# A change to a kernel

A Trainium2 kernel in raw Bass. Each change is traced through the code before it is run; then its result is given, and at the end why.

## The inputs

From the reference program:

~~~python
kernel_name = 'mk_gps_d1_gnn_r8_3b8bc5'
~~~

The reference program's inputs, by name, type and shape:

~~~text
x: float32 [1250, 512]
src: int32 [20000]
dst: int32 [20000]
edge_type_2: int32 [20000]
L0_gnn_basis1: float32 [30, 512, 512]
L0_gnn_att1: float32 [2, 30]
L0_gnn_gate_w1: float32 [2, 512, 1]
L0_gnn_root1: float32 [512, 512]
L0_gnn_bias1: float32 [512]
L0_gnn_basis2: float32 [30, 512, 512]
L0_gnn_att2: float32 [2, 30]
L0_gnn_gate_w2: float32 [2, 512, 1]
L0_gnn_root2: float32 [512, 512]
L0_gnn_bias2: float32 [512]
L0_mix_ln1_g: float32 [2, 512]
L0_mix_ln1_b: float32 [2, 512]
L0_mix_ln2_g: float32 [2, 512]
L0_mix_ln2_b: float32 [2, 512]
L0_mix_Wq: float32 [2, 512, 512]
L0_mix_bq: float32 [2, 512]
L0_mix_Wk: float32 [2, 512, 512]
L0_mix_bk: float32 [2, 512]
L0_mix_Wv: float32 [2, 512, 512]
L0_mix_bv: float32 [2, 512]
L0_mix_Wo: float32 [2, 512, 512]
L0_mix_bo: float32 [2, 512]
L0_mix_proj: float32 [2, 256, 64]
L0_mix_W1: float32 [2, 512, 2048]
L0_mix_b1: float32 [2, 2048]
L0_mix_W2: float32 [2, 2048, 512]
L0_mix_b2: float32 [2, 512]
L0_ffn_Wq: float32 [512, 1024]
L0_ffn_bq: float32 [1024]
L0_ffn_keys: float32 [8, 2, 256, 64]
L0_ffn_w_down: float32 [65536, 512]
L0_ffn_w_up: float32 [65536, 512]
~~~

## The kernel

This version passes the check below. Parts that the changes do not touch are left out, as marked.

~~~python
from contextlib import ExitStack
import concourse.bass as bass
from concourse import mybir
F32 = mybir.dt.float32
I32 = mybir.dt.int32
U32 = mybir.dt.uint32
ALU = mybir.AluOpType
ACT = mybir.ActivationFunctionType
AX = mybir.AxisListType.X
ds = bass.ds
NODES, DIM, EDGES = 1250, 512, 20000
P = 125
TILES = NODES // P
PAIRS = TILES // 2
PT = 2 * P
KC = DIM // 128
BASES, RELS = 30, 2
HEADS, HD, FEATS = 8, 64, 256
HID = 4 * DIM
HC = HID // 128
HH = HC // 2
GROUPS = EDGES // P
CELLS = RELS * NODES * NODES
COLT = RELS * TILES
NORM = HD ** -0.25
EPS_K = 1e-4
EPS_LN = 1e-5
PKH, NKEYS, TOPK, HALF = 8, 256, 8, 64
SLOTS = PKH * TOPK
RING = 16
ROUNDS = SLOTS // RING
DRING = 8
HOLD = 8
MAGIC = float(0x5F3759DF)
def build(nc, a, out):
    with ExitStack() as ctx:
        def sb(name, shape, dt=F32):
            return ctx.enter_context(nc.sbuf_tensor(name, shape, dt))
        def sem(name):
            return ctx.enter_context(nc.semaphore(name))
        def dram(name, shape, dt=F32):
            return nc.dram_tensor(name, shape, dt, kind="Internal").ap()
        adj = dram("adj", [CELLS + 128, 1])
        cells_t = dram("cells_t", [GROUPS, P])
        xn_d = dram("xn_d", [NODES, DIM])
        res_d = dram("res_d", [NODES, DIM])
        adj_zero = adj[0:CELLS, :].rearrange("(z p f w) o -> z p f (w o)", z=5, p=P, f=4)
        adj_2d = adj[0:CELLS, :].rearrange("(k r) o -> k (r o)", r=NODES)
        def tok(ap):
            return ap.rearrange("(t p) d -> p t d", p=P)
        h = sb("h", [P, TILES, DIM])
        ident = sb("ident", [128, 128])
        ones = sb("ones", [HEADS, P])
        zeros = sb("zeros", [128, 128])
        headsel = sb("headsel", [128, KC, HEADS])
        att_b = sb("att_b", [128, 2, RELS * BASES])
        wreg = sb("wreg", [128, 4, 4 * DIM])
        projbd = sb("projbd", [128, 2 * FEATS])
        biasb = sb("biasb", [P, 2, DIM])
        cols = sb("cols", [128, 64])
        big = sb("big", [128, 20480])
        qv = sb("qv", [128, 10200])
        stage = sb("stage", [128, 5120])
        ctx_flat = sb("ctx_flat", [128, 2 * HEADS * (HD + 1)])
        ctx_sb = ctx_flat[:, :].rearrange("p (u d) -> p u d", u=2 * HEADS)
        st6 = sb("st6", [P, TILES, 6])
        mv = sb("mv", [P, TILES, 2])
        rs = sb("rs", [P, 4, TILES])
        small = sb("small", [P, 408])
        psum = [ctx.enter_context(nc.psum_tensor(f"bank{i}", [128, 512], F32)) for i in range(8)]
        def view(region, at, shape, parts=128):
            n = 1
            for s in shape:
                n *= s
            v = region[0:parts, at:at + n]
            if len(shape) == 2:
                v = v.rearrange("p (a b) -> p a b", a=shape[0])
            if len(shape) == 3:
                v = v.rearrange("p (a b c) -> p a b c", a=shape[0], b=shape[1])
            return v
# ... lines 81 to 118 left out
        slabs = [region[0:P, 0:5000].rearrange("p (s c r) -> p s c r", s=2, c=COLT) for region in (wflat, qv)]
# ... lines 120 to 160 left out
        s_const = sem("constants_made")
        s_edge = sem("edges_loaded")
        s_cell = sem("cells_step")
        s_cellp = sem("cells_transposed")
        s_cellsb = sem("cells_t_copied")
        s_cellw = sem("cells_t_written")
        s_cellb = sem("cells_broadcast")
        s_code = sem("edge_code_made")
        s_idx = sem("edge_index_made")
        s_adjz = sem("adjacency_zeroed")
        s_stg = sem("group_index_staged")
        s_adj = sem("group_added")
        s_ln = sem("ln0_step")
        s_xnw = sem("xn_written")
        s_att = sem("att_loaded")
        block = ctx.enter_context(nc.Block())
        cellb = big[0:P, :].rearrange("p (c w) -> p c w", c=PAIRS)
        CHUNK = GROUPS // PAIRS
        e_raw = qv[0:P, 5000:5480].bitcast(I32).rearrange("p (s g) -> p s g", s=3)
        e_f = view(qv, 5480, [3, GROUPS], P)
        cell_ts = view(qv, 5960, [2, P])
        cell, code, flag, trash = (view(ctx_flat, 256 + GROUPS * n, [GROUPS], P) for n in range(4))
        wmask = view(ctx_flat, 256 + 4 * GROUPS, [P], P)
        zbuf = wflat[0:P, 6144:6144 + CELLS // (20 * P)]
        e_idx = sb("e_idx", [P, GROUPS], I32)
        e_cnt = sb("e_cnt", [P, GROUPS])
        g_idx = sb("g_idx", [P, 1], I32)
        g_cnt = sb("g_cnt", [P, 1])
        tick = sb("tick", [1, 12 + 2 + 4 * SLOTS // HOLD])
        holds = [0, 0]
        def hold_dve():
            holds[0] = (holds[0] + 1) % 12
            nc.vector.memset(tick[:, holds[0]:holds[0] + 1], 0.0)
        def hold_pool():
            holds[1] += 1
            return nc.gpsimd.tensor_tensor(tick[:, 11 + holds[1]:12 + holds[1]], ones[0:1, 0:1], ones[0:1, 0:1], ALU.add)
        def rsqrt(dve, s, n, src, c0, w, row=0):
            v, y, t = (rs[:, k, c0:c0 + w] for k in (1, row, 2))
            yi, vi = y.bitcast(I32), v.bitcast(I32)
            nc.vector.tensor_scalar(v, src, EPS_LN, None, ALU.add).then_inc(s, 1)
            dve.wait_ge(s, n + 1)
            nc.vector.tensor_scalar(yi, vi, -0.5, MAGIC, ALU.mult, ALU.add).then_inc(s, 1)
            n += 2
            for _ in range(4):
                dve.wait_ge(s, n)
                nc.vector.tensor_tensor(t, y, y, ALU.mult).then_inc(s, 1)
                dve.wait_ge(s, n + 1)
                nc.vector.tensor_tensor(t, t, v, ALU.mult).then_inc(s, 1)
                dve.wait_ge(s, n + 2)
                nc.vector.tensor_scalar(t, t, -0.5, 1.5, ALU.mult, ALU.add).then_inc(s, 1)
                dve.wait_ge(s, n + 3)
                nc.vector.tensor_tensor(y, y, t, ALU.mult).then_inc(s, 1)
                n += 4
            return n
        RSQ = 18
        LN0_DONE = 3 * TILES + RSQ
        def setup_pool():
# ... lines 218 to 222 left out
            nc.gpsimd.memset(zbuf, 0.0).then_inc(s_const, 1)
            nc.gpsimd.iota(trash.bitcast(I32), pattern=[[0, GROUPS]], base=CELLS, channel_multiplier=1).then_inc(s_const, 1)
            nc.gpsimd.wait_ge(s_const, 7)
            nc.gpsimd.affine_select(out=ident[:, :], in_=ident[:, :], compare_op=ALU.not_equal, fill=1.0, base=0,
# ... lines 227 to 233 left out
        CONSTS = 9 + 2 * KC
        def adjacency_pool(pool):
            pool.wait_ge(s_idx, 4)
            pool.wait_ge(s_adjz, 5 * 16)
            def add_group(g):
                nc.gpsimd.tensor_copy(g_idx[:, :], e_idx[:, ds(g, 1)]).then_inc(s_stg, 1)
                nc.gpsimd.tensor_copy(g_cnt[:, :], e_cnt[:, ds(g, 1)]).then_inc(s_stg, 1)
                pool.wait_ge(s_stg, g * 2 + 2)
                hold_pool()
                nc.gpsimd.indirect_dma_start(
                    out=adj, out_offset=bass.IndirectOffsetOnAxis(ap=g_idx[:, :], axis=0), in_=g_cnt[:, :],
                    in_offset=None, bounds_check=CELLS + 127, oob_is_err=True, compute_op=ALU.add).then_inc(s_adj, 16)
            add_group(0)
            with pool.Fori(1, GROUPS) as g:
                pool.wait_ge(s_adj, g * 16)
                add_group(g)
        def setup_sp(sp):
# ... lines 251 to 255 left out
            attn_loads_sp(sp, 0)
            sp.wait_ge(s_cellsb, 2)
            sp.dma_start(cells_t[0:128, :], cell_ts[:, 0, :]).then_inc(s_cellw, 16)
            sp.dma_start(cells_t[128:GROUPS, :], cell_ts[0:GROUPS - 128, 1, :]).then_inc(s_cellw, 16)
            sp.wait_ge(s_cellw, 32)
            sp.dma_start(cellb[:, :, 0:CHUNK * P], cells_t.rearrange("g p -> (g p)").partition_broadcast(P).rearrange("q (c w) -> q c w", c=PAIRS)).then_inc(s_cellb, 16)
            sp.wait_ge(s_ln, LN0_DONE)
            sp.dma_start(tok(xn_d), h[:, :, :]).then_inc(s_xnw, 16)
            sp.wait_ge(s_const, 7)
            for n in range(5):
                sp.dma_start(adj_zero[n], zbuf.unsqueeze(1).to_broadcast([P, 4, CELLS // (20 * P)])).then_inc(s_adjz, 16)
            sp.wait_ge(s_adjz, 5 * 16)
            wo_load_sp(sp, 0)
        def setup_dve(dve):
            dve.wait_ge(s_edge, 48)
            nc.vector.tensor_copy(e_f, e_raw).then_inc(s_cell, 1)
            dve.wait_ge(s_cell, 1)
            nc.vector.tensor_scalar(e_f[:, 2, :], e_f[:, 2, :], 0.0, float(NODES), ALU.not_equal, ALU.mult).then_inc(s_cell, 1)
            dve.wait_ge(s_cell, 2)
            nc.vector.tensor_tensor(e_f[:, 2, :], e_f[:, 2, :], e_f[:, 1, :], ALU.add).then_inc(s_cell, 1)
            dve.wait_ge(s_cell, 3)
            nc.vector.scalar_tensor_tensor(cell, e_f[:, 2, :], float(NODES), e_f[:, 0, :], ALU.mult, ALU.add).then_inc(s_cell, 1)
            dve.wait_ge(s_cellp, 1)
            nc.vector.tensor_copy(cell_ts[:, 0, :], psum[0][:, 0:P]).then_inc(s_cellsb, 1)
            nc.vector.tensor_copy(cell_ts[0:GROUPS - 128, 1, :], psum[0][0:GROUPS - 128, 128:128 + P]).then_inc(s_cellsb, 1)
            dve.wait_ge(s_xin, 16)
            for t in range(TILES):
                nc.vector.bn_stats(st6[:, t, :], h[:, t, :]).then_inc(s_ln, 1)
            dve.wait_ge(s_ln, TILES)
            for t in range(TILES):
                nc.vector.bn_aggr(mv[:, t, :], st6[:, t, :]).then_inc(s_ln, 1)
            dve.wait_ge(s_ln, 2 * TILES)
            rsqrt(dve, s_ln, 2 * TILES, mv[:, :, 1], 0, TILES)
            dve.wait_ge(s_ln, 2 * TILES + RSQ)
            for t in range(TILES):
                nc.vector.tensor_scalar(h[:, t, :], h[:, t, :], mv[:, t, 0:1], rs[:, 0, t:t + 1], ALU.subtract, ALU.mult).then_inc(s_ln, 1)
        def merge_dve(dve, i, first, count):
            dve.wait_ge(s_cellb, 16)
            for n in range(first, first + count):
                part = big[0:P, ds(i * 4096 + P * n, P)]
                nc.vector.scalar_tensor_tensor(part, part, cell[:, ds(i * CHUNK + n, 1)], wmask,
                                               ALU.is_equal, ALU.mult, accum_out=code[:, ds(i * CHUNK + n, 1)]).then_inc(s_code, 1)
        def edge_index_dve(dve):
            dve.wait_ge(s_code, GROUPS)
            nc.vector.tensor_copy(e_cnt[:, :], code).then_inc(s_idx, 1)
            nc.vector.tensor_scalar(flag, code, 256.0, None, ALU.is_ge).then_inc(s_cell, 1)
            nc.vector.tensor_copy(trash, trash.bitcast(I32)).then_inc(s_cell, 1)
            dve.wait_ge(s_cell, 6)
            nc.vector.tensor_tensor(trash, trash, cell, ALU.subtract).then_inc(s_idx, 1)
            dve.wait_ge(s_idx, 2)
            nc.vector.tensor_tensor(trash, trash, flag, ALU.mult).then_inc(s_idx, 1)
            dve.wait_ge(s_idx, 3)
            nc.vector.tensor_tensor(e_idx[:, :], trash, cell, ALU.add).then_inc(s_idx, 1)
        def setup_pe(pe):
            pe.wait_ge(s_const, CONSTS)
            pe.wait_ge(s_cell, 4)
            nc.tensor.transpose(psum[0][:, 0:P], cell[:, 0:128], ident[0:P, 0:P])
            nc.tensor.transpose(psum[0][0:GROUPS - 128, 128:128 + P], cell[:, 128:GROUPS], ident[0:P, 0:P]).then_inc(s_cellp, 1)
        ADDS = dict(w=13 * 16, pj=32, pjT=1, pjS=4, v1=1, stat=2 * TILES + RSQ, z=TILES, yT_pe=KC * PAIRS, yT=KC * PAIRS, q_pe=KC * PAIRS,
                    sq=2 * KC * PAIRS, k=KC * PAIRS, k_pe=KC * PAIRS, v_pe=TILES, v=TILES, dg_pe=PAIRS, dg=PAIRS,
                    kd_pe=4 * TILES, kmx=4 * TILES, kd=4 * TILES, gmx=5, gmx_pe=2, ksub=TILES, kx=TILES, kf=TILES, ctx_pe=TILES, cT=4, cT_pe=1, ctx=4,
                    qs=PAIRS, qd_pe=4 * TILES, qm=4 * TILES, qn=4 * TILES, qx=4 * TILES, qT_pe=4 * TILES, qT=4 * TILES, o_pe=TILES,
                    rd=2 * TILES, o=2 * TILES, oT_pe=TILES, oT=TILES, at_pe=TILES, hat=2 * TILES, mw=48, ln2=2 * TILES + RSQ,
                    z2=TILES, y2_pe=KC * PAIRS, y2=KC * PAIRS, f1_pe=HC * PAIRS, f1=HC * PAIRS, f2_pe=TILES, hf=2 * TILES)
        m = {name: sem("mix_" + name) for name in ADDS}
        s_comb = sem("bases_added")
        s_comb0 = sem("relation_sums_zeroed")
        s_basis = [sem(f"basis_ring_{n}") for n in range(4)]
        proj_st = ctx_flat[:, 0:256].rearrange("p (k d) -> p k d", k=2)
        W_LOADS = 12 * 16
        BLOCKS = 2 * BASES // PAIRS
        BRING = 4
        def sq1(ap):
            return ap.rearrange("p a b -> p (a b)")
        def wo_load_sp(sp, l):
            sp.wait_ge(m["w"], l * ADDS["w"] + W_LOADS)
            sp.dma_start(wreg[:, 3, :].rearrange("p (k n) -> p k n", k=KC), a["L0_mix_Wo"][l].rearrange("(k p) n -> p k n", p=128)).then_inc(m["w"], 16)
        def attn_loads_sp(sp, l):
            for n, name in enumerate(("Wq", "Wk", "Wv")):
                sp.dma_start(wreg[:, n, :].rearrange("p (k n) -> p k n", k=KC),
                             a["L0_mix_" + name][l].rearrange("(k p) n -> p k n", p=128)).then_inc(m["w"], 16)
            for c, name in ((c_g1, "ln1_g"), (c_b1, "ln1_b"), (c_g2, "ln2_g"), (c_b2, "ln2_b"), (c_bq, "bq"), (c_bk, "bk"), (c_h1, "b1")):
                sp.dma_start(c, a["L0_mix_" + name][l].rearrange("(k p) -> p k", p=128), allow_slow_non_contiguous=True).then_inc(m["w"], 16)
            for b, name in ((b_v, "bv"), (b_o, "bo")):
                sp.dma_start(b, a["L0_mix_" + name][l].partition_broadcast(P)).then_inc(m["w"], 16)
            for s in range(2):
                sp.dma_start(proj_st[:, :, 64 * s:64 * s + 64], a["L0_mix_proj"][l].rearrange("(k p) d -> p k d", p=128)).then_inc(m["pj"], 16)
        def mlp_loads_sp(sp, l):
            sp.wait_ge(m["ctx"], l * ADDS["ctx"] + 4)
            sp.dma_start(w1_sb, a["L0_mix_W1"][l].rearrange("(k p) n -> p k n", p=128)).then_inc(m["mw"], 16)
            sp.dma_start(w2_sb, a["L0_mix_W2"][l].rearrange("(k p) n -> p k n", p=128)).then_inc(m["mw"], 16)
            sp.dma_start(b_2, a["L0_mix_b2"][l].partition_broadcast(P)).then_inc(m["mw"], 16)
        def bases_sp(sp, l=0):
            sp.wait_ge(m["hat"], 2 + 2 * TILES)
            sp.sem_inc(s_comb, 2 * BRING)
            with sp.Fori(0, PAIRS) as i:
                for n in range(BLOCKS):
                    gl, b = n // (BLOCKS // 2), n % (BLOCKS // 2)
                    sp.wait_ge(s_comb, i * (2 * BLOCKS) + 2 * n + 2)
                    sp.dma_start(wreg[:, n % BRING, :].rearrange("p (k n) -> p k n", k=KC),
                                 a[f"L0_gnn_basis{gl + 1}"][ds(i * (BLOCKS // 2) + b, 1), :, :].rearrange("o (k p) n -> p (o k) n", p=128)
                                 ).then_inc(s_basis[n % BRING], 16)
        KD_BANKS = (6, 7, 4, 5)
        def ln1_dve(dve, l):
            n = l * ADDS["stat"]
            for t in range(TILES):
                nc.vector.bn_stats(st6[:, t, :], h[:, t, :]).then_inc(m["stat"], 1)
            dve.wait_ge(m["stat"], n + TILES)
            for t in range(TILES):
                nc.vector.bn_aggr(mv[:, t, :], st6[:, t, :]).then_inc(m["stat"], 1)
            dve.wait_ge(m["stat"], n + 2 * TILES)
            n = rsqrt(dve, m["stat"], n + 2 * TILES, mv[:, :, 1], 0, TILES)
            dve.wait_ge(m["stat"], n)
        def subtract_k(dve, l, t):
            kt = kdash[:, ds(t, 1), :].rearrange("p o (h m) -> p (o h) m", h=HEADS)
            nc.vector.tensor_tensor(kt, kt, sq1(kshift[:, ds(t, 1), :]).unsqueeze(2).to_broadcast([P, HEADS, FEATS]), ALU.subtract).then_inc(m["ksub"], 1)
        def attn1_dve(dve, l):
            dve.wait_ge(m["pjT"], l * ADDS["pjT"] + 1)
            for s in range(2):
                rows = slice(64 * s, 64 * s + 64)
                nc.vector.memset(projbd[rows, FEATS * (1 - s):FEATS * (2 - s)], 0.0).then_inc(m["pjS"], 1)
                nc.vector.tensor_scalar(projbd[rows, FEATS * s:FEATS * s + FEATS], psum[7][rows, 0:FEATS], NORM, None,
                                        ALU.mult).then_inc(m["pjS"], 1)
            if l == 1:
                dve.wait_ge(g_sem[1]["z"], 4 + 2 * TILES)
# ... lines 381 to 391 left out
            def norm1(i):
                dve.wait_ge(m["yT_pe"], l * ADDS["yT_pe"] + i * KC + KC)
                for j in range(2):
                    nc.vector.tensor_scalar(zst[:, j, :], sq1(h[:, ds(i * 2 + j, 1), :]), mv[:, ds(i * 2 + j, 1), 0:1].rearrange("p a b -> p (a b)"),
                                            rs[:, 0, ds(i * 2 + j, 1)], ALU.subtract, ALU.mult).then_inc(m["z"], 1)
            def pair(i, last):
                for c in range(KC):
                    dve.wait_ge(m["k_pe"], l * ADDS["k_pe"] + i * KC + c + 1)
                    nc.vector.tensor_scalar(k_t[:, c, :], psum[4 + c % 2][:, 0:PT], c_bk[:, c:c + 1], None, ALU.add).then_inc(m["k"], 1)
                    if l == 0:
                        merge_dve(dve, i, c * CHUNK // KC, CHUNK // KC)
                for j in range(2):
                    dve.wait_ge(m["v_pe"], l * ADDS["v_pe"] + i * 2 + j + 1)
                    nc.vector.tensor_tensor(v_aug[:, ds(i * 2 + j, 1), :, 0:HD].rearrange("p o h d -> p (o h) d"),
                                            psum[6 + j][0:P, :].rearrange("p (h d) -> p h d", h=HEADS),
                                            b_v.rearrange("p (h d) -> p h d", h=HEADS), ALU.add).then_inc(m["v"], 1)
                if not last:
                    norm1(i + 1)
                dve.wait_ge(m["dg_pe"], l * ADDS["dg_pe"] + i + 1)
                nc.vector.tensor_scalar(diag[:, ds(i * 2, 2), :, :].rearrange("p t s h -> p (t s h)"), psum[0][0:P, 0:32],
                                        0.5 * NORM * NORM, None, ALU.mult).then_inc(m["dg"], 1)
                for n in range(8):
                    j, c = n // 4, n % 4
# ... lines 415 to 425 left out
            dve.wait_ge(m["gmx"], l * ADDS["gmx"] + 2)
            nc.vector.tensor_scalar(kmax_d, ident[0:HEADS, 0:HEADS], kmax_t, None, ALU.mult).then_inc(m["gmx"], 1)
            dve.wait_ge(m["gmx_pe"], l * ADDS["gmx_pe"] + 2)
            nc.vector.tensor_copy(kmax_all, psum[1][0:P, 0:HEADS]).then_inc(m["gmx"], 1)
            dve.wait_ge(m["gmx"], l * ADDS["gmx"] + 4)
            dve.wait_ge(m["dg"], l * ADDS["dg"] + PAIRS)
            nc.vector.tensor_tensor(kshift, diag[:, :, 1, :], kmax_all.unsqueeze(1).to_broadcast([P, TILES, HEADS]), ALU.add).then_inc(m["gmx"], 1)
            dve.wait_ge(m["gmx"], l * ADDS["gmx"] + 5)
            dve.wait_ge(m["kd"], l * ADDS["kd"] + 4 + 4 * TILES)
# ... lines 435 to 454 left out
            def turn(i):
                pe.wait_ge(m["z"], l * ADDS["z"] + i * 2 + 2)
                pe.wait_ge(m["dg"], l * ADDS["dg"] + i + 1)
                for c in range(KC):
                    for j in range(2):
                        mm = nc.tensor.transpose(psum[c // 2][:, 256 * (c % 2) + P * j:256 * (c % 2) + P * j + P],
                                                 zst[:, j, 128 * c:128 * c + 128], ident[0:P, 0:P])
                    mm.then_inc(m["yT_pe"], 1)
# ... lines 463 to 508 left out
        def attn1_act(act, l):
            act.wait_ge(m["w"], l * ADDS["w"] + W_LOADS)
            def scale(i):
                for c in range(KC):
                    act.wait_ge(m["yT_pe"], l * ADDS["yT_pe"] + i * KC + 2 * (c // 2) + 2 + KC)
                    nc.scalar.activation(y_t[:, c, :], psum[c // 2][:, 256 * (c % 2):256 * (c % 2) + PT], ACT.Identity,
                                         bias=c_b1[:, c:c + 1], scale=c_g1[:, c:c + 1]).then_inc(m["yT"], 1)
            def pair(i, last):
                for c in range(KC):
                    act.wait_ge(m["q_pe"], l * ADDS["q_pe"] + i * KC + c + 1)
                    nc.scalar.activation(q_t[:, c, ds(i * PT, PT)], psum[2 + c % 2][:, 0:PT], ACT.Identity,
                                         bias=c_bq[:, c:c + 1])
                    nc.scalar.activation(sq[:, 0, c, :], psum[2 + c % 2][:, 0:PT], ACT.Square, bias=c_bq[:, c:c + 1]).then_inc(m["sq"], 1)
                    act.wait_ge(m["k"], l * ADDS["k"] + i * KC + c + 3)
                    nc.scalar.activation(sq[:, 1, c, :], k_t[:, c, :], ACT.Square).then_inc(m["sq"], 1)
# ... lines 524 to 534 left out
        def attn2_act(act, l):
            act.wait_ge(m["kd"], l * ADDS["kd"] + 4 + 4 * TILES)
            if l == 0:
                act.wait_ge(s_idx, 4)
                act.sem_inc(m["ctx_pe"], 2)
            with act.Fori(0, PAIRS) as i:
                for j in range(2):
                    act.wait_ge(m["ctx_pe"], l * ADDS["ctx_pe"] + i * 2 + j + 1)
                    nc.scalar.activation(v_st[:, j, :], v_aug[:, ds(i * 2 + j, 1), :, :].rearrange("p o h d -> p (o h d)"), ACT.Copy)
                    act.wait_ge(m["ksub"], l * ADDS["ksub"] + i * 2 + j + 1)
                    nc.scalar.activation(kfeat[:, j, :], sq1(kdash[:, ds(i * 2 + j, 1), :]), ACT.Exp).then_inc(m["kx"], 1)
        def attn2_dve(dve, l):
            def pair(i, last):
                for j in range(2):
                    dve.wait_ge(m["kx"], l * ADDS["kx"] + i * 2 + j + 1)
                    nc.vector.tensor_scalar(kfeat[:, j, :], kfeat[:, j, :], EPS_K, None, ALU.add).then_inc(m["kf"], 1)
                    if not last:
                        subtract_k(dve, l, i * 2 + (2 + j))
# ... lines 553 to 579 left out
        STEPS = 2 * KC
        QD_BANKS = (0, 1, 6, 7)
        def attn3_dve(dve, l):
            dve.wait_ge(m["ctx_pe"], l * ADDS["ctx_pe"] + 2 + TILES)
            nc.vector.tensor_copy(q_st, q_t[:, :, 0:PT]).then_inc(m["qs"], 1)
            def pair(i, last):
                def normalize(j):
                    dve.wait_ge(m["o_pe"], l * ADDS["o_pe"] + i * 2 + j + 1)
                    for b in range(2):
                        nc.vector.reciprocal(rden[:, j, 4 * b:4 * b + 4].unsqueeze(2),
                                             psum[4 + b][0:P, 0:4 * (HD + 1)].rearrange("p (h d) -> p h d", h=4)[:, :, HD:HD + 1]).then_inc(m["rd"], 1)
                    dve.wait_ge(m["rd"], l * ADDS["rd"] + i * 4 + 2 * j + 2)
                    for b in range(2):
                        nc.vector.tensor_tensor(o_sb[:, j, 256 * b:256 * b + 256].rearrange("p (h d) -> p h d", h=4),
                                                psum[4 + b][0:P, 0:4 * (HD + 1)].rearrange("p (h d) -> p h d", h=4)[:, :, 0:HD],
                                                rden[:, j, 4 * b:4 * b + 4].unsqueeze(2).to_broadcast([P, 4, HD]), ALU.mult).then_inc(m["o"], 1)
                def residual(j):
                    ht = sq1(h[:, ds(i * 2 + j, 1), :])
                    dve.wait_ge(m["at_pe"], l * ADDS["at_pe"] + i * 2 + j + 1)
                    nc.vector.tensor_tensor(ht, psum[3][0:P, :], ht, ALU.add).then_inc(m["hat"], 1)
                    dve.wait_ge(m["hat"], l * ADDS["hat"] + i * 4 + 2 * j + 3)
                    nc.vector.tensor_tensor(ht, ht, b_o, ALU.add).then_inc(m["hat"], 1)
                for n in range(STEPS + 2):
                    if n == 7:
                        normalize(0)
                    if n < STEPS:
# ... lines 606 to 609 left out
                        nc.vector.scalar_tensor_tensor(qneg[:, n % 4, :], qmax[:, n % 4, :], -1.0,
                                                       diag[:, ds(i * 2 + j, 1), 0, 2 * c:2 * c + 2].rearrange("p o s -> p (o s)"),
                                                       ALU.mult, ALU.subtract).then_inc(m["qn"], 1)
                    if n == STEPS - 1 and not last:
                        nc.vector.tensor_copy(q_st, q_t[:, :, ds(i * PT + PT, PT)]).then_inc(m["qs"], 1)
                    if n >= 2:
                        dve.wait_ge(m["qT_pe"], l * ADDS["qT_pe"] + i * STEPS + (n - 2) + 5)
                        nc.vector.tensor_scalar(qfeat_t[:, n % 2, :], psum[2 + n % 2][:, 0:4 * P], EPS_K, None, ALU.add).then_inc(m["qT"], 1)
                residual(0)
                normalize(1)
# ... lines 620 to 627 left out
                def turn(j):
                    act.wait_ge(m["oT_pe"], l * ADDS["oT_pe"] + i * 2 + j + 1)
                    nc.scalar.activation(o_t[:, j, :], psum[2][:, 0:4 * P], ACT.Copy).then_inc(m["oT"], 1)
# ... lines 631 to 654 left out
                def out_proj(j):
                    pe.wait_ge(m["o"], l * ADDS["o"] + i * 4 + 2 * j + 4)
                    pe.wait_ge(m["oT"], l * ADDS["oT"] + i * 2 + j + 1)
                    for k in range(KC):
                        mm = nc.tensor.transpose(psum[2][:, P * k:P * k + P], o_sb[:, j, 128 * k:128 * k + 128], ident[0:P, 0:P])
                    mm.then_inc(m["oT_pe"], 1)
                def out_mm(j):
                    pe.wait_ge(m["oT"], l * ADDS["oT"] + i * 2 + j + 2)
                    pe.wait_ge(m["hat"], l * ADDS["hat"] + i * 4 + 2 * j + 1)
                    for k in range(KC):
                        mm = nc.tensor.matmul(psum[3][0:P, :], o_t[:, j, P * k:P * k + P], wreg[:, 3, 512 * k:512 * k + 512],
                                              start=(k == 0), stop=(k == KC - 1))
                    mm.then_inc(m["at_pe"], 1)
# ... lines 668 to 701 left out
        def ln2_dve(dve, l):
            n = l * ADDS["ln2"]
            for t in range(TILES):
                nc.vector.bn_stats(st6[:, t, :], h[:, t, :]).then_inc(m["ln2"], 1)
            dve.wait_ge(m["ln2"], n + TILES)
            for t in range(TILES):
                nc.vector.bn_aggr(mv[:, t, :], st6[:, t, :]).then_inc(m["ln2"], 1)
            dve.wait_ge(m["ln2"], n + 2 * TILES)
            rsqrt(dve, m["ln2"], n + 2 * TILES, mv[:, :, 1], 0, TILES, row=3)
            dve.wait_ge(m["ln2"], n + LN2)
        def norm2(dve, l, i):
            dve.wait_ge(m["y2_pe"], l * ADDS["y2_pe"] + i * KC + KC)
            for j in range(2):
                nc.vector.tensor_scalar(zst[:, j, :], sq1(h[:, ds(i * 2 + j, 1), :]), sq1(mv[:, ds(i * 2 + j, 1), 0:1]), rs[:, 3, ds(i * 2 + j, 1)],
                                        ALU.subtract, ALU.mult).then_inc(m["z2"], 1)
        def ffn_take(dve, l, i):
            for j in range(2):
                ht = sq1(h[:, ds(i * 2 + j, 1), :])
                dve.wait_ge(m["f2_pe"], l * ADDS["f2_pe"] + i * 2 + j + 1)
                nc.vector.tensor_tensor(ht, psum[5 + j][0:P, :], ht, ALU.add).then_inc(m["hf"], 1)
                dve.wait_ge(m["hf"], l * ADDS["hf"] + i * 4 + 2 * j + 3)
                nc.vector.tensor_tensor(ht, ht, b_2, ALU.add).then_inc(m["hf"], 1)
        def mlp_dve(dve):
            dve.wait_ge(s_att, 32)
# ... lines 726 to 731 left out
            def combine(i, blocks):
                for n in blocks:
                    gl, b = n // (BLOCKS // 2), n % (BLOCKS // 2)
                    dve.wait_ge(s_basis[n % BRING], i * (16 * BLOCKS // BRING) + 16 * (n // BRING) + 16)
                    dve.wait_ge(s_comb, i * (2 * BLOCKS) + 2 * n + 2 * BRING)
                    for r in range(RELS):
                        nc.vector.scalar_tensor_tensor(wrel[:, gl, r, :], wreg[:, n % BRING, :], att_b[:, gl, ds(i * (BLOCKS // 2) + (r * BASES + b), 1)],
                                                       wrel[:, gl, r, :], ALU.mult, ALU.add).then_inc(s_comb, 1)
            with dve.Fori(0, PAIRS - 1) as i:
                combine(i, range(BLOCKS // 2))
# ... lines 742 to 747 left out
        def ffn_turn_pe(pe, l, i):
            pe.wait_ge(m["z2"], l * ADDS["z2"] + i * 2 + 2)
            for c in range(KC):
                for j in range(2):
                    mm = nc.tensor.transpose(psum[c // 2][:, 256 * (c % 2) + P * j:256 * (c % 2) + P * j + P],
                                             zst[:, j, 128 * c:128 * c + 128], ident[0:P, 0:P])
                mm.then_inc(m["y2_pe"], 1)
        def ffn_body_pe(pe, l, i, between=None):
            pe.wait_ge(m["y2"], l * ADDS["y2"] + i * KC + KC)
            for half in range(2):
# ... lines 758 to 775 left out
        def mlp_start_pe(pe, l):
            pe.wait_ge(m["mw"], l * ADDS["mw"] + 48)
            pe.wait_ge(m["hat"], l * ADDS["hat"] + 2 + 2 * TILES)
        def mlp_pe(pe):
            mlp_start_pe(pe, 0)
            pe.sem_inc(m["f1"], 4)
            pe.sem_inc(m["hf"], 2)
            ffn_turn_pe(pe, 0, 0)
            with pe.Fori(0, PAIRS - 1) as i:
                ffn_body_pe(pe, 0, i, between=lambda: ffn_turn_pe(pe, 0, i + 1))
            ffn_body_pe(pe, 0, PAIRS - 1)
        def ffn_scale_act(act, l, i):
            for c in range(KC):
                act.wait_ge(m["y2_pe"], l * ADDS["y2_pe"] + i * KC + 2 * (c // 2) + 2 + KC)
                nc.scalar.activation(y_t[:, c, :], psum[c // 2][:, 256 * (c % 2):256 * (c % 2) + PT], ACT.Identity,
                                     bias=c_b2[:, c:c + 1], scale=c_g2[:, c:c + 1]).then_inc(m["y2"], 1)
        def ffn_gelu_act(act, l, i):
            for n in range(HC):
                act.wait_ge(m["f1_pe"], l * ADDS["f1_pe"] + i * HC + n + 1)
                nc.scalar.activation(act_t[:, n % HH, :], psum[F1_BANKS[n % 4]][:, 0:PT], ACT.Gelu, bias=c_h1[:, n:n + 1]).then_inc(m["f1"], 1)
        def mlp_act(act):
            ffn_scale_act(act, 0, 0)
            with act.Fori(0, PAIRS - 1) as i:
                ffn_gelu_act(act, 0, i)
                ffn_scale_act(act, 0, i + 1)
            ffn_gelu_act(act, 0, PAIRS - 1)
        g_names = "w x xT_pe xT gt_pe gt z_pe z r agg out xin st".split()
        g_sem = [{n: sem(f"gcn{gl}_{n}") for n in g_names} for gl in range(2)]
        s_slab = [[sem(f"gcn{gl}_slab_{j}") for j in range(2)] for gl in range(2)]
        OUT_DONE = 4 + 2 * TILES
        COMB_DONE = 2 * BRING + 2 * 2 * BASES
        b_g = b_v
        xin = view(stage, 2024, [2, DIM], P)
        def gcn_sp(sp, gl):
            g = g_sem[gl]
            if gl == 0:
                sp.wait_ge(s_comb, COMB_DONE)
                sp.wait_ge(m["hf"], 2 + 2 * TILES)
                sp.wait_ge(s_xnw, 16)
            else:
                sp.wait_ge(g_sem[0]["r"], 2 + TILES)
            sp.dma_start(root_sb, a[f"L0_gnn_root{gl + 1}"].rearrange("(k p) n -> p k n", p=128)).then_inc(g["w"], 16)
            for r in range(RELS):
                sp.dma_start(c_gate[:, :, r], a[f"L0_gnn_gate_w{gl + 1}"][r].rearrange("(k p) o -> p (k o)", p=128), allow_slow_non_contiguous=True).then_inc(g["w"], 16)
            sp.dma_start(b_g, a[f"L0_gnn_bias{gl + 1}"].partition_broadcast(P)).then_inc(g["w"], 16)
            if gl == 0:
                with sp.Fori(0, PAIRS) as i:
                    sp.wait_ge(g["xT_pe"], i * 2 + 2)
                    sp.dma_start(gx, tok(xn_d)[:, ds(i * 2, 2), :]).then_inc(g["x"], 16)
            def load_slab(i, j):
                sp.dma_start(slabs[gl][:, j, :, :], adj_2d[:, ds(i * PT + j * P, P)].rearrange("(c p) r -> p c r", p=P)).then_inc(s_slab[gl][j], 16)
            if gl == 0:
                sp.wait_ge(s_adj, 16 * GROUPS)
                load_slab(0, 0)
                load_slab(0, 1)
            else:
                load_slab(0, 0)
                sp.wait_ge(g["r"], 2 + TILES)
                sp.wait_ge(g_sem[0]["agg"], 2 + TILES)
                load_slab(0, 1)
                attn_loads_sp(sp, 1)
            sp.sem_inc(g["agg"], 2)
            with sp.Fori(1, PAIRS) as i:
                for j in range(2):
                    sp.wait_ge(g["agg"], i * 2 + j + 1)
                    load_slab(i, j)
        def gcn_x_act(act, gl):
            g = g_sem[gl]
            with act.Fori(0, PAIRS) as i:
                act.wait_ge(g["out"], i * 4 + 4)
                act.dma_start(xin, tok(a["x"])[:, ds(i * 2, 2), :]).then_inc(g["xin"], 16)
                act.wait_ge(g["out"], i * 4 + 8)
                act.dma_start(tok(res_d)[:, ds(i * 2, 2), :], gx).then_inc(g["st"], 16)
        def gcn_pe(pe, gl):
# ... lines 850 to 860 left out
                    mm.then_inc(g["xT_pe"], 1)
                for j in range(2):
                    pe.wait_ge(g["xT"], i * 2 + j + 1)
                    for k in range(KC):
                        mm = nc.tensor.matmul(psum[j][0:P, 500:502], gx_t[:, j, P * k:P * k + P], c_gate[:, k, :], start=(k == 0), stop=(k == KC - 1))
                    mm.then_inc(g["gt_pe"], 1)
                    for r in range(RELS):
                        pe.wait_ge(g["z"], i * 4 + 2 * j + r + 1)
                        for k in range(KC):
                            mm = nc.tensor.matmul(psum[2 + 3 * j + r][0:P, :], gx_t[:, j, P * k:P * k + P], wrel[:, gl, r, 512 * k:512 * k + 512],
                                                  start=(k == 0), stop=(k == KC - 1))
                        mm.then_inc(g["z_pe"], 1)
                    pe.wait_ge(g["r"], i * 2 + j + 1)
                    for k in range(KC):
                        mm = nc.tensor.matmul(psum[4 + 3 * j][0:P, :], gx_t[:, j, P * k:P * k + P], root_sb[:, k, :], start=(k == 0), stop=(k == KC - 1))
                    mm.then_inc(g["z_pe"], 1)
            pe.wait_ge(g["z"], 4 + 2 * TILES)
            pe.wait_ge(g["gt"], 2 + TILES)
            pe.sem_inc(g["out"], 4)
            with pe.Fori(0, PAIRS) as i:
                for j in range(2):
                    pe.wait_ge(s_slab[gl][j], i * 16 + 16)
                    pe.wait_ge(g["out"], i * 4 + 2 * j + 1)
                    for c in range(COLT):
                        mm = nc.tensor.matmul(psum[j][0:P, :], slabs[gl][:, j, c, :], zrel[:, c, :], start=(c == 0), stop=(c == COLT - 1))
                    mm.then_inc(g["agg"], 1)
        def gcn_act(act, gl):
            g = g_sem[gl]
            act.sem_inc(g["gt"], 2)
            act.sem_inc(g["xT_pe"], 2)
            with act.Fori(0, PAIRS) as i:
                for j in range(2):
                    act.wait_ge(g["xT_pe"], i * 2 + j + 3)
                    nc.scalar.activation(gx_t[:, j, :], psum[j][:, 0:4 * P], ACT.Copy).then_inc(g["xT"], 1)
                for j in range(2):
                    act.wait_ge(g["gt_pe"], i * 2 + j + 1)
                    nc.scalar.activation(gate[:, j, :], psum[j][0:P, 500:502], ACT.Sigmoid).then_inc(g["gt"], 1)
                    act.wait_ge(g["gt"], i * 2 + j + 3)
                    for r in range(RELS):
                        act.wait_ge(g["z_pe"], i * 6 + 3 * j + r + 1)
                        nc.scalar.activation(sq1(zrel[:, ds(i * 2 + (j + r * TILES), 1), :]), psum[2 + 3 * j + r][0:P, :], ACT.Identity,
                                             scale=gate[:, j, r:r + 1]).then_inc(g["z"], 1)
        def gcn_dve(dve, gl):
# ... lines 904 to 908 left out
            with dve.Fori(0, PAIRS) as i:
# ... lines 910 to 912 left out
                for j in range(2):
                    dve.wait_ge(g["z_pe"], i * 6 + 3 * j + 3)
                    nc.vector.tensor_tensor(sq1(xroot[:, ds(i * 2 + j, 1), :]), psum[4 + 3 * j][0:P, :], b_g, ALU.add).then_inc(g["r"], 1)
            with dve.Fori(0, PAIRS) as i:
                if gl == 1:
                    dve.wait_ge(g["st"], i * 16 + 16)
                for j in range(2):
                    dve.wait_ge(g["agg"], i * 2 + j + 3)
                    t = i * 2 + j
                    dst = sq1(x1[:, ds(t, 1), :]) if gl == 0 else gx[:, j, :]
                    nc.vector.tensor_tensor(dst, psum[j][0:P, :], sq1(xroot[:, ds(t, 1), :]), ALU.add).then_inc(g["out"], 1)
                    dve.wait_ge(g["out"], i * 4 + 2 * j + 5)
                    if gl == 0:
                        nc.vector.tensor_scalar(dst, dst, 0.0, None, ALU.max).then_inc(g["out"], 1)
                    else:
                        dve.wait_ge(g["xin"], i * 16 + 16)
                        nc.vector.tensor_tensor(dst, dst, xin[:, j, :], ALU.add).then_inc(g["out"], 1)
        p_w, p_keys, p_keysT, p_keysS, p_res, p_h, p_ln, p_x, p_xT_pe, p_xT, p_q_pe, p_q, p_s_pe, p_top, p_exp, p_slots, p_vals, p_dn, p_up, p_diag, p_out = (
            sem("mem_" + n) for n in ("weights keys keysT_pe keys_placed residual_in h ln x xT_pe xT q_pe q s_pe top exp slots vals dots_done "
# ... lines 932 to 938 left out
        QB = 4
        EXP_AT = 48
        TAKE_AT = 40
        LN3 = 4 + RSQ
        def landed(t, j, n):
            return t * (16 * 2 * ROUNDS) + 16 * (j * 2 * ROUNDS + n // RING + 1)
# ... lines 945 to 955 left out
            def store(i, j):
                sp.wait_ge(p_out, i * 2 + (j + 2))
                sp.dma_start(tok(out)[:, ds(i * 2 + j, 1), :], acc_of[j].unsqueeze(1)).then_inc(s_out[j], 16)
# ... lines 959 to 994 left out
        def mem_pe(pe):
# ... lines 996 to 1007 left out
            def scores(t, j, hh):
                pe.wait_ge(p_q, t * PKH + (j * PKH + hh + 1))
                pe.wait_ge(p_top, t * TOPN + (j * TOPN + 4 * max(hh - 1, 0) + 16))
                nc.tensor.matmul(psum[3 + hh % 2][0:P, :], pq_t[:, hh, :], keybd[:, hh, :], start=True, stop=True).then_inc(p_s_pe, 1)
            def queries(b):
                for hh in range(QB * b, QB * b + QB):
                    for k in range(KC):
                        mm = nc.tensor.matmul(psum[1 + b][:, P * (hh % QB):P * (hh % QB) + P], wqf[:, k, 128 * hh:128 * hh + 128],
                                              xl_t[:, P * k:P * k + P], start=(k == 0), stop=(k == KC - 1), skip_group_check=True)
                mm.then_inc(p_q_pe, 1)
            def turn(t, j):
                pe.wait_ge(p_x, t + (j + 1))
                for k in range(KC):
                    mm = nc.tensor.transpose(psum[0][:, P * k:P * k + P], xl[:, j % 2, 128 * k:128 * k + 128], ident[0:P, 0:P])
                mm.then_inc(p_xT_pe, 1)
                pe.wait_ge(p_xT, t + (j + 1))
                queries(0)
                queries(1)
            def rows(t, j, first, n):
                if first == 0:
                    pe.wait_ge(p_out, t + (j + 1))
                for s in range(first, first + n):
                    pe.wait_ge(p_diag, t * SLOTS + (j * SLOTS + s + 2))
                    pe.wait_ge(s_row[s % RING], landed(t, j, SLOTS + s))
                    nc.tensor.matmul(psum[7][0:P, :], diags[:, s % DRING, :], ring[s % RING], start=(s == 0), stop=(s == SLOTS - 1),
                                     skip_group_check=True).then_inc(p_up, 1)
            def tile(t, j):
                scores(t, j + 1, 0)
                scores(t, j + 1, 1)
                for hh in range(2, PKH):
                    rows(t, j, 2 * hh - 4, 2)
                    scores(t, j + 1, hh)
                rows(t, j, 2 * PKH - 4, SLOTS - 2 * PKH + 4)
# ... lines 1041 to 1054 left out
        def mem_act(act):
            act.wait_ge(p_keysT, 1)
            act.wait_ge(p_w, 32)
            for s in range(2):
                for b in range(4):
                    rows = slice(64 * s, 64 * s + 64)
                    nc.scalar.activation(keybd[rows, 2 * b:2 * b + 2, NKEYS * s:NKEYS * s + NKEYS],
                                         psum[2 + b][rows, :].rearrange("p (h m) -> p h m", h=2), ACT.Copy).then_inc(p_keysS, 1)
            ffn_scale_act(act, 1, 0)
            ffn_gelu_act(act, 1, 0)
            def turn(t, j):
                act.wait_ge(p_xT_pe, t + (j + 1))
                nc.scalar.activation(xl_t, psum[0][:, 0:4 * P], ACT.Copy).then_inc(p_xT, 1)
                for hh in range(PKH):
                    b = hh // QB
                    if hh % QB == 0:
                        act.wait_ge(p_q_pe, t * 2 + (2 * j + b + 1))
                    nc.scalar.activation(pq_t[:, hh, :], psum[1 + b][:, P * (hh % QB):P * (hh % QB) + P], ACT.Identity,
                                         bias=c_bqf[:, hh:hh + 1]).then_inc(p_q, 1)
            def exps(t, j):
                act.wait_ge(p_exp, t * 2 + (2 * j + 1))
                nc.scalar.activation(probs.rearrange("p h k -> p (h k)"), probs.rearrange("p h k -> p (h k)"), ACT.Exp).then_inc(p_exp, 1)
            def place(t, j, first, n):
                if first == 0:
                    act.wait_ge(p_vals, t + (j + 1))
                for s in range(first, first + n):
                    act.wait_ge(p_up, t * SLOTS + (j * SLOTS + s - DRING + 1 + RING))
                    nc.scalar.activation(diags[:, s % DRING, :], ident[0:P, 0:P], ACT.Copy, scale=vals[:, s:s + 1]).then_inc(p_diag, 1)
            def tile(t, j):
                place(t, j, 0, EXP_AT)
                exps(t, j + 1)
                place(t, j, EXP_AT, SLOTS - EXP_AT)
# ... lines 1087 to 1100 left out
            def step(ins, sync=True):
                nonlocal n
                ins.then_inc(p_top, 1)
                n += 1
                if sync:
                    dve.wait_ge(p_top, t * TOPN + n)
                    hold_dve()
# ... lines 1108 to 1139 left out
        TOPN = 4 * PKH + 2 + 2 * PKH + 4 + 6 + 1 + 3
# ... lines 1141 to 1161 left out
            def norm3(t, j):
                nc.vector.tensor_scalar(xl[:, j, :], sq1(h[:, ds(t, 1), :]), mvm[:, j, 0:1], rs[:, 0, j:j + 1], ALU.subtract, ALU.mult).then_inc(p_x, 1)
            def dots(i, j, first=0, n=SLOTS):
                for s in range(first, first + n):
                    dve.wait_ge(s_row[s % RING], landed(i * 2, j, s))
                    nc.vector.tensor_tensor_reduce(out=ring[s % RING], in0=ring[s % RING], in1=xl[:, j, :], scale=1.0, scalar=0.0,
                                                   op0=ALU.mult, op1=ALU.add, accum_out=inner[:, s:s + 1]).then_inc(p_dn, 1)
            def weigh(i, j):
                dve.wait_ge(p_dn, i * (2 * SLOTS) + ((j + 1) * SLOTS))
                dve.wait_ge(p_diag, i * (2 * SLOTS) + (j * SLOTS + 1))
                nc.vector.scalar_tensor_tensor(vals, inner, 0.0, probs.rearrange("p h k -> p (h k)"), ALU.max, ALU.mult).then_inc(p_vals, 1)
            def take(i, j):
                dve.wait_ge(s_out[j], i * 16 + 16)
                dve.wait_ge(p_up, i * (2 * SLOTS) + (RING + (j + 1) * SLOTS))
                nc.vector.tensor_tensor(acc_of[j], psum[7][0:P, :], sq1(h[:, ds(i * 2 + j, 1), :]), ALU.add).then_inc(p_out, 1)
# ... lines 1177 to 1208 left out
        def _(sp):
            setup_sp(sp)
            mlp_loads_sp(sp, 0)
            bases_sp(sp)
            gcn_sp(sp, 0)
            gcn_sp(sp, 1)
            wo_load_sp(sp, 1)
            mlp_loads_sp(sp, 1)
            mem_sp(sp)
        @block.gpsimd
        def _(pool):
            setup_pool()
            adjacency_pool(pool)
            mem_pool(pool)
        @block.tensor
        def _(pe):
            setup_pe(pe)
            for l in range(2):
                attn1_pe(pe, l)
                attn2_pe(pe, l)
                attn3_pe(pe, l)
                if l == 0:
                    mlp_pe(pe)
                    gcn_pe(pe, 0)
                    gcn_pe(pe, 1)
            mem_pe(pe)
        @block.scalar
        def _(act):
            for l in range(2):
                attn1_act(act, l)
                attn2_act(act, l)
                attn3_act(act, l)
                if l == 0:
                    mlp_act(act)
                    gcn_act(act, 0)
                    gcn_act(act, 1)
                    gcn_x_act(act, 1)
            mem_act(act)
        @block.vector
        def _(dve):
            setup_dve(dve)
            for l in range(2):
                attn1_dve(dve, l)
                attn2_dve(dve, l)
                attn3_dve(dve, l)
                if l == 0:
                    mlp_dve(dve)
                    ln1_dve(dve, 1)
                    gcn_dve(dve, 0)
                    gcn_dve(dve, 1)
            mem_dve(dve)
def kernel(**inputs):
# ... lines 1261 to 1265 left out
    for name, value in inputs.items():
        v = np.ascontiguousarray(value)
        arrays["in_" + name] = v
        aps[name] = nc.dram_tensor("in_" + name, v.shape, mybir.dt.from_np(v.dtype), kind="ExternalInput").ap()
    out = nc.dram_tensor("out", (NODES, DIM), F32, kind="ExternalOutput").ap()
# ... lines 1271 to 1274 left out
~~~

## The check

Each version is built for the chip and then run in the instruction-level simulator with its race detector on. The run must end, and the outputs must be finite and agree with the reference within bounds. A version can fail by a data race, a semaphore race, a deadlock, NaN or inf, wrong values, a read of memory that it has not written, or a refusal by the build. The simulator fills memory that was never written with NaN and refuses most reads of bytes that still belong to an earlier tile.

## Change 1, to the kernel above

~~~diff
--- before.py
+++ after.py
@@ -45,7 +45,7 @@
         xn_d = dram("xn_d", [NODES, DIM])
         res_d = dram("res_d", [NODES, DIM])
         adj_zero = adj[0:CELLS, :].rearrange("(z p f w) o -> z p f (w o)", z=5, p=P, f=4)
-        adj_2d = adj[0:CELLS, :].rearrange("(k r) o -> k (r o)", r=NODES)
+        adj_t = adj[0:CELLS, :].rearrange("(t p n) o -> t p (n o)", p=P, n=COLT * P)
         def tok(ap):
             return ap.rearrange("(t p) d -> p t d", p=P)
         h = sb("h", [P, TILES, DIM])
@@ -179,6 +179,7 @@
         e_raw = qv[0:P, 5000:5480].bitcast(I32).rearrange("p (s g) -> p s g", s=3)
         e_f = view(qv, 5480, [3, GROUPS], P)
         cell_ts = view(qv, 5960, [2, P])
+        e_q = qv[0:P, 6210:6530].bitcast(I32).rearrange("p (s g) -> p s g", s=2)
         cell, code, flag, trash = (view(ctx_flat, 256 + GROUPS * n, [GROUPS], P) for n in range(4))
         wmask = view(ctx_flat, 256 + 4 * GROUPS, [P], P)
         zbuf = wflat[0:P, 6144:6144 + CELLS // (20 * P)]
@@ -274,7 +275,17 @@
             dve.wait_ge(s_cell, 2)
             nc.vector.tensor_tensor(e_f[:, 2, :], e_f[:, 2, :], e_f[:, 1, :], ALU.add).then_inc(s_cell, 1)
             dve.wait_ge(s_cell, 3)
-            nc.vector.scalar_tensor_tensor(cell, e_f[:, 2, :], float(NODES), e_f[:, 0, :], ALU.mult, ALU.add).then_inc(s_cell, 1)
+            for n, row in enumerate((0, 2)):
+                nc.vector.tensor_scalar(e_q[:, n, :], e_f[:, row, :], 4195.0, None, ALU.mult).then_inc(s_cell, 1)
+            dve.wait_ge(s_cell, 5)
+            nc.vector.tensor_scalar(e_q, e_q, 19, None, ALU.logical_shift_right).then_inc(s_cell, 1)
+            nc.vector.scalar_tensor_tensor(e_f[:, 0, :], e_f[:, 2, :], float(COLT * P), e_f[:, 0, :], ALU.mult, ALU.add).then_inc(s_cell, 1)
+            dve.wait_ge(s_cell, 6)
+            nc.vector.tensor_copy(e_f[:, 1:3, :], e_q).then_inc(s_cell, 1)
+            dve.wait_ge(s_cell, 8)
+            nc.vector.tensor_tensor(e_f[:, 1, :], e_f[:, 1, :], e_f[:, 2, :], ALU.subtract).then_inc(s_cell, 1)
+            dve.wait_ge(s_cell, 9)
+            nc.vector.scalar_tensor_tensor(cell, e_f[:, 1, :], float(COLT * P * P - P), e_f[:, 0, :], ALU.mult, ALU.add).then_inc(s_cell, 1)
             dve.wait_ge(s_cellp, 1)
             nc.vector.tensor_copy(cell_ts[:, 0, :], psum[0][:, 0:P]).then_inc(s_cellsb, 1)
             nc.vector.tensor_copy(cell_ts[0:GROUPS - 128, 1, :], psum[0][0:GROUPS - 128, 128:128 + P]).then_inc(s_cellsb, 1)
@@ -300,7 +311,7 @@
             nc.vector.tensor_copy(e_cnt[:, :], code).then_inc(s_idx, 1)
             nc.vector.tensor_scalar(flag, code, 256.0, None, ALU.is_ge).then_inc(s_cell, 1)
             nc.vector.tensor_copy(trash, trash.bitcast(I32)).then_inc(s_cell, 1)
-            dve.wait_ge(s_cell, 6)
+            dve.wait_ge(s_cell, 12)
             nc.vector.tensor_tensor(trash, trash, cell, ALU.subtract).then_inc(s_idx, 1)
             dve.wait_ge(s_idx, 2)
             nc.vector.tensor_tensor(trash, trash, flag, ALU.mult).then_inc(s_idx, 1)
@@ -308,7 +319,7 @@
             nc.vector.tensor_tensor(e_idx[:, :], trash, cell, ALU.add).then_inc(s_idx, 1)
         def setup_pe(pe):
             pe.wait_ge(s_const, CONSTS)
-            pe.wait_ge(s_cell, 4)
+            pe.wait_ge(s_cell, 10)
             nc.tensor.transpose(psum[0][:, 0:P], cell[:, 0:128], ident[0:P, 0:P])
             nc.tensor.transpose(psum[0][0:GROUPS - 128, 128:128 + P], cell[:, 128:GROUPS], ident[0:P, 0:P]).then_inc(s_cellp, 1)
         ADDS = dict(w=13 * 16, pj=32, pjT=1, pjS=4, v1=1, stat=2 * TILES + RSQ, z=TILES, yT_pe=KC * PAIRS, yT=KC * PAIRS, q_pe=KC * PAIRS,
@@ -823,7 +834,9 @@
                     sp.wait_ge(g["xT_pe"], i * 2 + 2)
                     sp.dma_start(gx, tok(xn_d)[:, ds(i * 2, 2), :]).then_inc(g["x"], 16)
             def load_slab(i, j):
-                sp.dma_start(slabs[gl][:, j, :, :], adj_2d[:, ds(i * PT + j * P, P)].rearrange("(c p) r -> p c r", p=P)).then_inc(s_slab[gl][j], 16)
+                flat = slabs[gl][:, j, :, :].rearrange("p c r -> p (c r)")
+                for rows in (slice(0, 112), slice(112, P)):
+                    sp.dma_start(flat[rows, :], adj_t[ds(i * 2 + j, 1), rows, :].rearrange("o p n -> p (o n)")).then_inc(s_slab[gl][j], 16)
             if gl == 0:
                 sp.wait_ge(s_adj, 16 * GROUPS)
                 load_slab(0, 0)
@@ -879,7 +892,7 @@
             pe.sem_inc(g["out"], 4)
             with pe.Fori(0, PAIRS) as i:
                 for j in range(2):
-                    pe.wait_ge(s_slab[gl][j], i * 16 + 16)
+                    pe.wait_ge(s_slab[gl][j], i * 32 + 32)
                     pe.wait_ge(g["out"], i * 4 + 2 * j + 1)
                     for c in range(COLT):
                         mm = nc.tensor.matmul(psum[j][0:P, :], slabs[gl][:, j, c, :], zrel[:, c, :], start=(c == 0), stop=(c == COLT - 1))
~~~

### Trace

1. The hunks in order.
- `adj_2d` becomes `adj_t`, shape [10, 125, 2500] over `adj[0:CELLS]` (DRAM).
- New `e_q`: `qv[0:P, 6210:6530]` as I32, shape [125, 2, 160].
- `setup_dve`: the one write of `cell` becomes seven instructions on `e_f`, `e_q`, `cell`, each incrementing `s_cell`.
- `edge_index_dve`: wait on `s_cell` 6 becomes 12.
- `setup_pe`: wait on `s_cell` 4 becomes 10.
- `load_slab`: one DMA becomes two (rows 0:112, 112:125), both on `s_slab[gl][j]`.
- `gcn_pe`: wait on `s_slab` becomes `i * 32 + 32`.

2. The index the layout needs. Call `e_f[:, 0, :]` d (0..1249) and `e_f[:, 2, :]` after its add k (0..2499). The old cell was k·1250 + d. The old load gave slab[p, c, r] = cell with k = c·125 + p and d = t·125 + r, where t = 2i + j. The new load gives flat[p, c·125 + r] = adj[t·312500 + p·2500 + c·125 + r]. With qd = d // 125 and qk = k // 125 the needed cell is qd·312500 + (k − 125qk)·2500 + 125qk + d − 125qd = 2500k + d + (qd − qk)·312375. The code's constant `COLT * P * P - P` = 20·15625 − 125 = 312375, and `COLT * P` = 2500. The formula agrees.

3. Is the quotient right? `4195.0` then shift 19: 4195·125 = 524375 against 2^19 = 524288, an excess of 87 per 125. x = 124: 520180 >> 19 = 0. x = 125: 524375 >> 19 = 1. x = 1249: 5239555 < 5242880, so 9. x = 2499: 10483305 < 10485760, so 19. In general x = 125q + 124 needs 87q + 520180 < 524288, true for q ≤ 47. The largest product, 10483305, is below 2^24 = 16777216, so the fp32 multiply and the I32 write are exact integers with nothing to round.

4. Is the final cell exact in fp32? 2500·2499 + 1249 = 6248749. The term (qd − qk)·312375 lies between −19·312375 = −5935125 and 9·312375. All are below 2^24. Case d = 1249, k = 2499: 6248749 − 10·312375 = 3124999 = CELLS − 1. Case d = 0, k = 2499: 6247500 − 5935125 = 312375, which is p = 124, c = 19: 124·2500 + 2375 = 312375. Case d = 130, k = 1: 2630 + 312375 = 315005 = 312500 + 2500 + 5. The map is one-to-one on [0, CELLS), so the `is_equal` merge and `bounds_check=CELLS + 127` see the same equalities and range as before.

5. `s_cell` counts. After the add the value is 3. The two multiplies bring 4 and 5. After `wait_ge(s_cell, 5)` come the shift and the `scalar_tensor_tensor` (6, 7), the copy (8), the subtract (9), `cell` (10). `setup_pe` waits for 10, reachable only when all ten are complete. `edge_index_dve` adds `flag` and `trash` for 11 and 12, matching its wait of 12; the offset from old to new is 6 in both waits. Only the vector engine increments `s_cell` in the printed lines.

6. Suspicion: can `dve.wait_ge(s_cell, 6)` be met by the `scalar_tensor_tensor` instead of the shift? Both are issued after the wait for 5 with nothing between them. Both increments ride on instructions of one engine. The Trainium skill, "PSUM — Partial Sum Buffer", states that the VectorE queue is strict FIFO and that an attached increment fires on completion of its instruction. It gives no reordering for this engine, so the sixth increment is the shift's. The copy's read of `e_q` is thereby ordered after the shift's write.

7. Suspicion: the copy `tensor_copy(e_f[:, 1:3, :], e_q)` writes row 2, which the `scalar_tensor_tensor` just before it reads as `e_f[:, 2, :]`. The wait before the copy is 6, and that instruction's completion is 7. So no semaphore covers this write-after-read. The reader is the instruction directly ahead on the same in-order queue. It streams its inputs from the start, and the copy writes row 1 (160 elements) before it reaches row 2. The hazard the skill measures for consecutive vector instructions is a stale read after a write, which this pair is not. Whether the race detector demands a wait for a same-engine write-after-read, the Trainium skill does not say. The order here rests on the queue alone, and the step stays partly open.

8. The other pairs in the new block. The `scalar_tensor_tensor` overwrites row 0, which the first multiply read; the wait for 5 covers both multiplies. The subtract reads rows 1 and 2 after the wait for 8. The last instruction reads row 1 after the wait for 9, and row 0, written at 7, which 9 includes. Row 1's earlier reader, the add, finished at 3.

9. `e_q` bytes. `cell_ts` covers 5960 to 6210, so `e_q` starts directly behind it and ends at 6530 < 10200; the gl = 1 slab uses `qv[0:5000]`. Both rows are written by the multiplies before the shift reads them. Other views of `qv` are defined in left-out lines. All `e_q` accesses end before count 8, and the tensor engine does nothing until count 10, so attention results derived from matmuls land later. The printed early loads target `wreg`, column views, biases and `proj_st`; part of `setup_sp` is left out.

10. Legality. The shift has I32 input and output with the integer 19 in SBUF on VectorE. The Trainium skill, "DVE: scalar operands, raw-bit mode, write accounting and state across instructions", states that logical shifts are exact on the 32-bit lane. All operands start at partition 0. The DMA destinations are slices of dim 0, each row a contiguous 10000 bytes on both sides; `c r` merges because the slab view has strides 125 and 1. Shapes are [112, 2500] and [13, 2500] on both sides.

11. Suspicion: two DMAs share `s_slab[gl][j]`. The Trainium skill, "DMA: Bandwidth & Descriptors", warns that a partial count can be filled by a second DMA in flight. The wait is for the full sum: i = 0 needs 32, i = 2 needs 96, i = 4 needs 160, and five loads of 32 give 160. Can load i + 1 fill the count for load i? The reload waits `g["agg"] >= i * 2 + j + 1`, with 2 added by `sp.sem_inc`. For i = 1, j = 0 it needs 3, the first matmul group, which itself waited for 32. For j = 1 it needs 4. For i = 4, j = 1 it needs 10, group (3, 1). So each pair is issued only after the wait on the previous total passed and the slot's reader finished. `sp.wait_ge(s_adj, 16 * GROUPS)` still stands before the first read of `adj`.

12. Weighing. The arithmetic, layout and counts agree, and no fault is certain. The riskiest new access is the copy into `e_f[:, 2, :]` behind its reader: `dve.wait_ge(s_cell, 6)` orders only `e_q`, and queue order carries the rest. If the detector rejects that pair, a data race comes first; a build refusal of the shift ranks below it. The forecast is a pass, with moderate confidence.

Verdict before the run: it passes the check (chance of passing: 66 in 100).

### Result

The version failed with a data race.

~~~text
RaceCondition: Single-core race (core 0)
WRITE(qv) without proper synchronization with prior op READ(qv) which is DVE instruction #7, but this WRITE is only synchronized with DVE instructions through #6.
Prior Instruction I-6654 : DVE TensorScalarPtr out=[dt.float32@qv_set+5480:[[10200, 125], [1, 160]]] in=[dt.float32@qv_set+5800:[[10200, 125], [1, 160]], 2500, dt.float32@qv_set+5480:[[10200, 125], [1, 160]]] op0=AluOpType.mult reverse0=False op1=AluOpType.add reverse1=False apply_transpose=False is_tensor_scalar_addr=False is_scalar_tensor_tensor=True is_tensor_tensor_scan=False negate_second_output=False  update:S[cells_step]++1
Current Instruction I-6656 : DVE TensorCopy wait:S[cells_step]>=6 out=[dt.float32@qv_set+5640:[[10200, 125], [1, 320]]] in=[dt.int32@qv_set+6210:[[10200, 125], [1, 320]]]  update:S[cells_step]++1
~~~

## Trying a fix

Step 7 found this pair. The reader is DVE instruction #7, `scalar_tensor_tensor` on `e_f[:, 2, :]` at qv+5800; the writer is the copy into qv+5640 to 5960, synchronized only through #6 by `wait:S[cells_step]>=6`. The wait has to count the seventh increment.

~~~diff
--- before.py
+++ after.py
@@ -281,5 +281,5 @@
             nc.vector.tensor_scalar(e_q, e_q, 19, None, ALU.logical_shift_right).then_inc(s_cell, 1)
             nc.vector.scalar_tensor_tensor(e_f[:, 0, :], e_f[:, 2, :], float(COLT * P), e_f[:, 0, :], ALU.mult, ALU.add).then_inc(s_cell, 1)
-            dve.wait_ge(s_cell, 6)
+            dve.wait_ge(s_cell, 7)
             nc.vector.tensor_copy(e_f[:, 1:3, :], e_q).then_inc(s_cell, 1)
             dve.wait_ge(s_cell, 8)
~~~

With a wait for 7, the copy follows both the shift that wrote `e_q` and the reader of row 2. Seven increments precede it, so the wait can be met, and counts 8, 9, 10 and 12 stay as they are. The remaining risk is a second fault hidden behind this early one, in the bytes of `e_q`, the conversion to I32 or the paired slab loads. These agree on paper, so a pass is likely. Chance of passing: 80 in 100.

The patched version passed the check.

The pass confirms that one count closes the reported race and that the rest of the change meets this check's bounds. It does not settle the patched version's behaviour on a chip, where it was not run. The patch cures the fault: the copy is ordered behind the completed read of row 2. The only thing given up is any overlap of the copy with that reader; all of the change stays. The printed lines show no second place that needs mending.

## Why change 1 failed

The deciding rule comes from the message: a write on the vector engine must be synchronized with an earlier read of the same bytes on that engine, and queue order does not count.

Before the change, no instruction followed the last reader of row 2 with a write to it in the printed chain. That reader wrote `cell`, which lies in `ctx_flat`, and each earlier rewrite of the row stood behind a wait for the instruction before it.

Harm on a chip is not settled (not run). The Trainium skill, "VectorE: DVE Perf Modes", gives its stale-data measurements for read-after-write, and says that a next instruction that is not held starts earlier.

The trace in hindsight. Step 7 found the pair and left it open; step 12 then forecast a pass on "queue order carries the rest". It assumed that issue order counts as synchronization, although step 5's own counts showed the gap. Step 8 had closed the matching write-after-read on row 0 with a semaphore wait, and row 2 had none.

Step 7's comfort, "the copy writes row 1 (160 elements) before it reaches row 2", is also unsafe. By the same page of the Trainium skill, an SBUF copy of even length can run in 2×_2P mode. There the second port starts halfway, at element 160 of 320, which is the start of row 2 (likely here, not run).

The deciding counts in steps 5 and 8 hold. The shift, which step 12 ranked second as a build risk, stands unchanged in the patched version.

To carry over. When a chain of vector instructions reuses a row as scratch, compare the wait before each write with the count of the last reader of those bytes, not only with the count of the producer of its input. In a chain like this one, a write whose waits all stop short of that reader, with no explicit drain between them, is a race for this checker, even on one engine.
